# A change to a kernel

A Trainium2 kernel in Tile. Each change is traced through the code before it is run; then its result is given, and at the end why.

## The inputs

From the reference program:

~~~python
kernel_name = 'mk_macaron_d1_jaxref_r4_f4f024'
~~~

The reference program's inputs, by name, type and shape:

~~~text
L0_attn_x: float32 [4, 2048, 256]
L0_attn_ln1_w: float32 [256]
L0_attn_qw: float32 [256, 256]
L0_attn_kw: float32 [256, 256]
L0_attn_vw: float32 [256, 256]
L0_attn_bw: float32 [256, 8]
L0_attn_aw: float32 [256, 8]
L0_attn_A_log: float32 [8]
L0_attn_dt_bias: float32 [8]
L0_attn_gw: float32 [256, 256]
L0_attn_onorm_w: float32 [32]
L0_attn_ow: float32 [256, 256]
L0_attn_ln2_w: float32 [256]
L0_attn_fcw: float32 [256, 1024]
L0_attn_pw: float32 [1024, 256]
L0_ffn_router_w: float32 [8, 256]
L0_ffn_wg: float32 [8, 256, 1024]
L0_ffn_wu: float32 [8, 256, 1024]
L0_ffn_wd: float32 [8, 1024, 256]
~~~

## The kernel

This version passes the check below. Parts that the changes do not touch are left out, as marked.

~~~python
from contextlib import ExitStack
import numpy as np
import concourse.bass as bass
import concourse.tile as tile
from concourse import mybir
from concourse._compat import with_exitstack
F32 = mybir.dt.float32
BF16 = mybir.dt.bfloat16
I32 = mybir.dt.int32
AF = mybir.ActivationFunctionType
ALU = mybir.AluOpType
AX = mybir.AxisListType
PSUM = bass.MemoryType.PSUM
DRAM = bass.MemoryType.DRAM
P = 128
B = 4
C = 32
GC = 4
D = 256
H = 8
HD = 32
E = 8
FF = 1024
LN_EPS = 1e-5
RMS_EPS = 1e-6
RSQRT_MAGIC = float(0x5F3759DF)
_COLS = {}
_W = 0
for _n, _w in (
    ("ident", P), ("blk", P), ("after", P), ("upto", P), ("prior", P), ("mle", C), ("eye", C), ("rev8", E),
    ("before", P), ("iota", P), ("below", C),
):
    _COLS[_n] = (_W, _W + _w)
    _W += _w
_KEPT = _COLS["before"][0]
_PLACE = _W
_PLACES = 64
_FIND = _W + 4 * _PLACES
_STEPS = 60
_FINDS = 2 * P + E + _STEPS
def constants():
    p = np.arange(P)
    b, t = p // C, p % C
    same = b[:, None] == b[None, :]
    c = {
        "ident": np.eye(P),
        "blk": same,
        "before": same & (t[:, None] < t[None, :]),
        "after": same & (t[:, None] > t[None, :]),
# ... lines 50 to 57 left out
    out = np.zeros((P, _FIND + _FINDS), np.float32)
    for n, (lo, hi) in _COLS.items():
        out[:, lo:hi] = c[n]
    ch = np.arange(_PLACES)[None, :]
# ... lines 62 to 66 left out
    steps = [k << b for b in range(28, -1, -2) for k in range(4)]
    find = (
        p[:, None] // k == p[None, :] // k, p[:, None] < p[None, :], p[:, None] == k * np.arange(E),
        np.broadcast_to(np.array(steps, np.int32).view(np.float32), (P, _STEPS)),
    )
    out[:, _FIND:] = np.concatenate(find, axis=1)
    return out
def bc(ap, axes, shape):
    for a in axes:
        ap = ap.unsqueeze(a)
    return ap.to_broadcast(list(shape))
@with_exitstack
def macaron_kernel(
    ctx: ExitStack,
    tc: tile.TileContext,
    x, ln1_w, qw, kw, vw, bw, aw, A_log, dt_bias, gw, onorm_w, ow, ln2_w, fcw, pw,
    router_w, wg, wu, wd, consts, out,
):
    nc = tc.nc
    T = x.shape[1]
    NCH = T // C
    NG = NCH // GC
    N = B * T
    CAP = max(1, int(1.25 * N / E))
    NT = -(-CAP // P)
    HC = NCH // 2
    assert NT * P == CAP and NCH == _PLACES
    xf, outf = (a.rearrange("b t d -> (b t) d") for a in (x, out))
    cpool = ctx.enter_context(tc.tile_pool(name="consts", bufs=1))
    dram = ctx.enter_context(tc.tile_pool(name="scratch", bufs=1, space=DRAM))
    cst = cpool.tile([P, _KEPT], F32, name="cst")
    nc.sync.dma_start(out=cst, in_=consts[:, :_KEPT])
    K = {n: cst[:, lo:hi] for n, (lo, hi) in _COLS.items() if hi <= _KEPT}
    ident = K["ident"]
    before16 = cpool.tile([P, P], BF16, name="before16")
    blk16 = cpool.tile([P, P], BF16, name="blk16")
    iota16 = cpool.tile([P, P], BF16, name="iota16")
    ident16 = cpool.tile([P, P], BF16, name="ident16")
    below16 = cpool.tile([P, C], BF16, name="below16")
    with tc.tile_pool(name="cst_b", bufs=1) as bp:
        brief = bp.tile([P, _W - _KEPT], F32, name="cst_b")
        nc.sync.dma_start(out=brief, in_=consts[:, _KEPT:_W])
        for n, dst in (("before", before16), ("iota", iota16), ("below", below16)):
            nc.vector.tensor_copy(dst, brief[:, _COLS[n][0] - _KEPT : _COLS[n][1] - _KEPT])
        nc.vector.tensor_copy(blk16, K["blk"])
        nc.vector.tensor_copy(ident16, K["ident"])
    rw = cpool.tile([P, 2, E], F32, name="rw")
    with tc.tile_pool(name="rwp", bufs=1) as rp, tc.tile_pool(name="rwps", bufs=1, space=PSUM) as rps:
        rw_raw = rp.tile([E, D], F32, name="rw_raw")
        nc.sync.dma_start(out=rw_raw, in_=router_w)
        rwt = rps.tile([P, 2, E], F32, name="rwt")
        for k in range(2):
            nc.tensor.transpose(rwt[:, k, :], rw_raw[:, k * P : (k + 1) * P], ident[:E, :E])
        nc.vector.tensor_copy(rw, rwt)
    def rsqrt(pool, y, a, n, tag):
        half = pool.tile([P, n], F32, tag=f"rsq_h{tag}", name="rsq_h")
        w = pool.tile([P, n], F32, tag=f"rsq_w{tag}", name="rsq_w")
        nc.vector.tensor_scalar(y.bitcast(I32), a.bitcast(I32), -0.5, RSQRT_MAGIC, ALU.mult, ALU.add)
        nc.vector.tensor_scalar(half, a, -0.5, None, ALU.mult)
        for _ in range(3):
            nc.vector.tensor_tensor(w, y, y, ALU.mult)
            nc.vector.tensor_tensor(w, w, half, ALU.mult)
            nc.vector.scalar_tensor_tensor(y, w, 1.5, y, ALU.add, ALU.mult)
    def load_group(xt, g, rows):
        for b in range(B):
            r0 = b * T + g * GC * C
            nc.sync.dma_start(
                out=xt[b * C : (b + 1) * C, :, :],
                in_=rows[r0 : r0 + GC * C, :].rearrange("(c t) d -> t c d", t=C),
            )
    def store_group(rows, xt, g):
        for b in range(B):
            r0 = b * T + g * GC * C
            nc.sync.dma_start(
                out=rows[r0 : r0 + GC * C, :].rearrange("(c t) d -> t c d", t=C),
                in_=xt[b * C : (b + 1) * C, :, :],
            )
    def top2(pool, logits, W):
        n = logits.shape[1]
        TE = [P, n, E]
        def t(shape, name):
            return pool.tile(shape, F32, tag=f"t2_{name}", name=name)
# ... lines 149 to 157 left out
        for k in range(2):
# ... lines 159 to 164 left out
            if k == 0:
                nc.vector.scalar_tensor_tensor(pr, ohk, -2.0, pr, ALU.mult, ALU.add)
            oh.append(ohk)
            mk.append(mxk)
        den = t([P, n], "den")
        nc.vector.tensor_tensor(den, mk[0], mk[1], ALU.add)
# ... lines 171 to 176 left out
    def first_norm(brief, W, xn_d):
        MC = 8
        xc, nc_ = (a.rearrange("(p c) d -> p c d", p=P) for a in (xf, xn_d))
        logits = brief.tile([P, NCH, E], F32, name="logits")
        with tc.tile_pool(name="in", bufs=3) as ip, tc.tile_pool(name="in_t", bufs=3, space=PSUM) as tps, tc.tile_pool(
            name="in_l", bufs=2, space=PSUM
        ) as lps:
            some = [MC // 2] * 2
            c0 = 0
            for IC in some + [MC] * ((NCH - 2 * MC) // MC) + some:
                xt = ip.tile([P, MC, D], F32, name="xt_in")[:, :IC, :]
                nc.sync.dma_start(out=xt, in_=xc[:, c0 : c0 + IC, :])
                st = ip.tile([P, MC, 6], F32, name="in_st")
                mv = ip.tile([P, MC, 2], F32, name="in_mv")[:, :IC, :]
# ... lines 191 to 193 left out
                ve = ip.tile([P, MC], F32, name="in_ve")[:, :IC]
                nc.vector.tensor_scalar(ve, mv[:, :, 1], LN_EPS, None, ALU.add)
                r = ip.tile([P, MC], F32, name="in_r")[:, :IC]
                rsqrt(ip, r, ve, IC, "in")
                nm = ip.tile([P, MC], F32, name="in_nm")[:, :IC]
                nc.vector.scalar_tensor_tensor(nm, mv[:, :, 0], -1.0, r, ALU.mult, ALU.mult)
                xn = ip.tile([P, MC, D], F32, name="in_xn")[:, :IC, :]
                for c in range(IC):
                    if c % 2:
                        nc.scalar.activation(
                            xn[:, c, :], xt[:, c, :], AF.Identity, scale=r[:, c : c + 1], bias=nm[:, c : c + 1]
                        )
                    else:
                        nc.vector.tensor_scalar(
                            xn[:, c, :], xt[:, c, :], mv[:, c, 0:1], r[:, c : c + 1], ALU.subtract, ALU.mult
                        )
                nc.sync.dma_start(out=nc_[:, c0 : c0 + IC, :], in_=xn)
                pl = lps.tile([P, MC, E], F32, name="pl_in")[:, :IC, :]
                for c in range(0, IC, 2):
                    tp = tps.tile([P, 2, 2, P], F32, name="tp_in")
                    for i in range(2):
                        for k in range(2):
                            nc.tensor.transpose(tp[:, i, k, :], xn[:, c + i, k * P : (k + 1) * P], ident)
                    xnT = ip.tile([P, 2, 2, P], F32, name="in_xnT")
                    nc.scalar.copy(xnT, tp)
                    for i in range(2):
                        for k in range(2):
                            nc.tensor.matmul(
                                pl[:, c + i, :], xnT[:, i, k, :], rw[:, k, :], start=(k == 0), stop=(k == 1)
                            )
                nc.scalar.copy(logits[:, c0 : c0 + IC, :], pl)
                c0 += IC
                if c0 % (2 * MC) == 0:
# ... lines 227 to 229 left out
    def load_expert(wp, e):
        wg_e = wp.tile([P, 2, FF], F32, name="wg_e")
        wu_e = wp.tile([P, 2, FF], F32, name="wu_e")
        wd_e = wp.tile([P, FF // P, D], F32, name="wd_e")
        behind(nc.sync.dma_start(out=wg_e, in_=wg[e].rearrange("(k p) f -> p k f", p=P)))
        behind(nc.sync.dma_start(out=wu_e, in_=wu[e].rearrange("(k p) f -> p k f", p=P)))
        behind(nc.sync.dma_start(out=wd_e, in_=wd[e].rearrange("(k p) d -> p k d", p=P)))
        return wg_e, wu_e, wd_e
    def route(brief, m, W, wp, ready):
        aM = brief.tile([P, E, NCH], BF16, name=f"aM_{m}")
        bM = brief.tile([P, E, NCH], BF16, name=f"bM_{m}")
        wM = [brief.tile([P, E, NCH], BF16, name=f"wM{k}_{m}") for k in range(3)]
        assert NCH <= 256
        ET = [P, E, NCH]
        by_row = m == 1
        with tc.tile_pool(name=f"route{m}", bufs=1) as rp, tc.tile_pool(
            name=f"route_b{m}", bufs=2
        ) as rb, tc.tile_pool(name=f"route_ps{m}", bufs=1, space=PSUM) as ps, tc.tile_pool(
            name=f"route_pb{m}", bufs=2, space=PSUM
        ) as psb:
            find = rp.tile([P, _FINDS], F32, name="find")
            nc.sync.dma_start(out=find, in_=consts[:, _FIND:])
            expert16 = rp.tile([P, P], BF16, name="expert16")
            nc.vector.tensor_copy(expert16, find[:, :P])
            ahead16 = rp.tile([P, P], BF16, name="ahead16")
            nc.vector.tensor_copy(ahead16, find[:, P : 2 * P])
            first = find[:, 2 * P : 2 * P + E]
            steps = find[:, 2 * P + E :].bitcast(I32)
            ones16 = rp.tile([P, P], BF16, name="ones16")
            nc.vector.memset(ones16, 1.0)
            on = rp.tile([P, 2, E, NCH], F32, name="on")
            nc.gpsimd.memset(on, 1.0)
            nc.gpsimd.memset(on[:, :, :, 0:1], 0.0)
            rest = W
            for k in range(3):
                nc.scalar.copy(wM[k], rest)
                if k < 2:
                    less = rp.tile(ET, F32, name=f"less{k}")
# ... lines 268 to 270 left out
            WL = rp.tile([P, N // 16], F32, name="WL")
            nc.sync.dma_start(out=WL, in_=wl_d.rearrange("e (k p) c -> (e k) (p c)", k=P // E))
            ready.extend(load_expert(wp, e) for e in range(2))
            if by_row:
                for c in range(0, N, N // 8):
                    behind(nc.sync.dma_start(out=x1_d[c : c + N // 8, :], in_=xf[c : c + N // 8, :]))
            tl = rp.tile([P, 1], I32, name="tl")
            nc.vector.memset(tl, 0)
            for n in range(_STEPS // 4):
                cand = rb.tile([P, 4], I32, tag="cand", name="cand")
# ... lines 281 to 283 left out
                cnt = rb.tile([P, 3], F32, tag="cnt", name="cnt")
                for k in range(3):
                    over = rb.tile([P, N // 16], BF16, tag="over", name="over")
# ... lines 287 to 290 left out
                cnt16 = rb.tile([P, 3], BF16, tag="cnt16", name="cnt16")
                nc.vector.tensor_scalar(cnt16, cnt, -256.0, None, ALU.add)
                pc = psb.tile([P, 3], F32, tag="pc", name="pc")
                nc.tensor.matmul(pc, expert16, cnt16, start=True, stop=True)
                nc.vector.scalar_tensor_tensor(
                    cand[:, 1:].bitcast(F32), pc, float(CAP - 256 * P // E), cand[:, 1:].bitcast(F32),
                    ALU.is_ge, ALU.mult,
                )
                tl = rb.tile([P, 1], I32, tag="tl", name="tl")
                nc.vector.tensor_reduce(tl.bitcast(F32), cand.bitcast(F32), AX.X, ALU.max)
            PE3 = [P, 3, E]
            t3 = rp.tile(PE3, BF16, name="t3")
            tf = [rp.tile([P, E], F32, name=f"tf{k}") for k in range(2)]
# ... lines 304 to 308 left out
            p3 = psb.tile(PE3, F32, tag="pc", name="p3")
            nc.tensor.matmul(
                p3.rearrange("p k e -> p (k e)"), ones16, t3.rearrange("p k e -> p (k e)"), start=True, stop=True
            )
            thr = rp.tile([P, E], F32, name="thr")
            nc.vector.tensor_reduce(thr, p3.rearrange("p k e -> p e k"), AX.X, ALU.add)
            above = rp.tile(ET, F32, name="above")
            equal = rp.tile(ET, BF16, name="equal")
            upto = rp.tile([P, 2, E, NCH], F32, name="upto")
            eq_c = rp.tile(ET, F32, name="eq_c")
# ... lines 319 to 321 left out
            if by_row:
                nc.scalar.copy(eq_c, equal)
            else:
                pt = psb.tile(ET, F32, tag="pc", name="pt")
                nc.tensor.matmul(pt.rearrange(flat), blk16, equal.rearrange(flat), start=True, stop=True)
                nc.scalar.copy(eq_c, pt)
            nc.vector.tensor_tensor(above, W, thr_b, ALU.is_gt)
            if not by_row:
                pe = psb.tile(ET, F32, tag="pc", name="pe")
                nc.tensor.matmul(pe.rearrange(flat), before16, equal.rearrange(flat), start=True, stop=True)
            for k, x_ in enumerate((above, eq_c)):
                nc.vector.tensor_tensor_scan(
# ... lines 334 to 336 left out
            last16 = rp.tile([P, E], BF16, name="last16")
            nc.vector.tensor_copy(last16, upto[:, 0, :, NCH - 1])
            last_e = rp.tile([P, E], BF16, name="last_e")
            last = rp.tile([P, E], F32, name="last")
            po = ps.tile(PE3, F32, name="po")
            nc.tensor.matmul(po[:, 0, :], ahead16, last16, start=True, stop=True)
            nc.tensor.matmul(po[:, 1, :], ones16, last16, start=True, stop=True)
            if by_row:
                nc.vector.tensor_copy(last_e, upto[:, 1, :, NCH - 1])
                nc.tensor.matmul(po[:, 2, :], ahead16, last_e, start=True, stop=True)
            else:
                nc.vector.tensor_copy(last, upto[:, 1, :, NCH - 1])
                nc.tensor.matmul(po[:, 2, :], K["prior"], last, start=True, stop=True)
            nc.vector.tensor_tensor(eq_c, upto[:, 1], eq_c, ALU.subtract)
            if not by_row:
                nc.vector.tensor_tensor(eq_c, eq_c, pe, ALU.add)
            off = rp.tile(PE3, F32, name="off")
            nc.vector.tensor_copy(off, po)
            more = rp.tile([P, E], F32, name="more")
            nc.vector.scalar_tensor_tensor(more, off[:, 1], -float(CAP), off[:, 2], ALU.add, ALU.add)
            nc.vector.tensor_tensor(eq_c, eq_c, bc(more, [2], ET), ALU.add)
            kept = rp.tile(ET, F32, name="kept")
            nc.vector.scalar_tensor_tensor(kept, eq_c, 0.0, equal, ALU.is_lt, ALU.mult)
            nc.vector.scalar_tensor_tensor(kept, eq_c, float(CAP + 1), kept, ALU.add, ALU.mult)
            pm = rp.tile(ET, F32, name="pm")
# ... lines 362 to 364 left out
            pmi = rp.tile(ET, I32, name="pmi")
            nc.vector.tensor_scalar(pmi, pm, -1.0, None, ALU.add)
            ai = rp.tile(ET, I32, name="ai")
            nc.vector.tensor_scalar(ai, pmi, P - 1, None, ALU.bitwise_and)
            nc.vector.tensor_copy(aM, ai)
            bi = rp.tile(ET, I32, name="bi")
# ... lines 371 to 373 left out
    def places(rp, m):
        lo = _PLACE + 2 * (m - 1) * NCH
        place = rp.tile([P, 2 * NCH], F32, name="place")
        nc.sync.dma_start(out=place, in_=consts[:, lo : lo + 2 * NCH])
        place16 = rp.tile([P, 2, NCH], BF16, name="place16")
        nc.vector.tensor_copy(place16.rearrange("p a c -> p (a c)"), place)
        return place16
    def experts(m, wp, ready, place16, aM, bM, wM, xn_d, acc):
        with tc.tile_pool(name=f"ex{m}", bufs=2) as ep, tc.tile_pool(name=f"ex_g{m}", bufs=4) as gp, tc.tile_pool(
            name=f"ex_ps{m}", bufs=2, space=PSUM
        ) as ps, tc.tile_pool(name=f"ex_p1{m}", bufs=1, space=PSUM) as ps1:
            for e in range(E):
                wg_e, wu_e, wd_e = ready[e] if e < len(ready) else load_expert(wp, e)
                bb = ep.tile([P, NCH, 5, NT], BF16, name="bb")
                SH = [P, NCH, NT]
                one = ep.tile(SH, BF16, name="one")
                nc.vector.tensor_tensor(
                    one, bc(bM[:, e, :], [2], SH), bc(iota16[:, :NT], [1], SH), ALU.is_equal
                )
                for k, of in enumerate((place16[:, 0], place16[:, 1], *(w[:, e, :] for w in wM))):
                    nc.vector.tensor_tensor(bb[:, :, k, :], one, bc(of, [2], SH), ALU.mult)
                pi = ps1.tile([P, 5, NT], F32, name="pi")
                for hf in range(NCH // HC):
                    oa = ep.tile([P, HC, P], BF16, name="oa")
                    nc.vector.tensor_tensor(
                        oa, bc(aM[:, e, hf * HC : (hf + 1) * HC], [2], [P, HC, P]),
                        bc(iota16, [1], [P, HC, P]), ALU.is_equal,
                    )
                    for c in range(HC):
                        cc = hf * HC + c
                        nc.tensor.matmul(pi, oa[:, c, :], bb[:, cc, :, :], start=(cc == 0), stop=(cc == NCH - 1))
                pis = ep.tile([P, 5, NT], F32, name="pis")
                nc.vector.tensor_copy(pis, pi)
                idx = ep.tile([P, NT], I32, name="idx")
                nc.vector.scalar_tensor_tensor(idx, pis[:, 0, :], float(P), pis[:, 1, :], ALU.mult, ALU.add)
                ws = ep.tile([P, NT], F32, name="ws")
                nc.vector.tensor_tensor(ws, pis[:, 3, :], pis[:, 4, :], ALU.add)
                nc.vector.tensor_tensor(ws, ws, pis[:, 2, :], ALU.add)
                xT = ep.tile([P, 2, CAP], F32, name="xT")
                for t in range(NT):
                    xg = gp.tile([P, D], F32, name="xg")
                    nc.gpsimd.indirect_dma_start(
                        out=xg, out_offset=None, in_=xn_d[:],
                        in_offset=bass.IndirectOffsetOnAxis(ap=idx[:, t : t + 1], axis=0),
                    )
                    tp = ps1.tile([P, 2, P], F32, name="tpx")
                    for k in range(2):
                        nc.tensor.transpose(tp[:, k, :], xg[:, k * P : (k + 1) * P], ident)
                    nc.vector.tensor_copy(xT[:, :, t * P : (t + 1) * P], tp)
                for t0 in range(0, NT, 4):
                    nt = min(4, NT - t0)
                    n = nt * P
                    cols = slice(t0 * P, t0 * P + n)
                    hT = ep.tile([P, FF // P, 4 * P], F32, name="hT")
                    for f in range(FF // P):
                        fs = slice(f * P, (f + 1) * P)
                        pg = ps.tile([P, 4 * P], F32, name="pg")
                        pu = ps.tile([P, 4 * P], F32, name="pu")
                        for k in range(2):
                            nc.tensor.matmul(pg[:, :n], wg_e[:, k, fs], xT[:, k, cols], start=(k == 0), stop=(k == 1))
                        for k in range(2):
                            nc.tensor.matmul(pu[:, :n], wu_e[:, k, fs], xT[:, k, cols], start=(k == 0), stop=(k == 1))
                        sg = ep.tile([P, 4 * P], F32, name="sg")
                        nc.scalar.activation(sg[:, :n], pg[:, :n], AF.Silu)
                        nc.vector.tensor_tensor(hT[:, f, :n], sg[:, :n], pu[:, :n], ALU.mult)
                    for t in range(t0, t0 + nt):
                        po = ps.tile([P, D], F32, name="po")
                        for f in range(FF // P):
                            nc.tensor.matmul(
                                po, hT[:, f, (t - t0) * P : (t - t0 + 1) * P], wd_e[:, f, :],
                                start=(f == 0), stop=(f == FF // P - 1),
                            )
                        eo = gp.tile([P, D], F32, name="eo")
                        nc.scalar.activation(eo, po, AF.Identity, scale=ws[:, t : t + 1])
                        nc.gpsimd.indirect_dma_start(
                            out=acc[:], out_offset=bass.IndirectOffsetOnAxis(ap=idx[:, t : t + 1], axis=0),
                            in_=eo, in_offset=None, compute_op=ALU.add,
                        )
    def attention(x1_d, logits, xn_d, x2_d):
        GH = GC * H
        CH = [P, GC, H]
        CHI = [P, GC, H, C]
        HF = C // 2
        with ExitStack() as st:
            def pool(name, bufs, **kw):
                return st.enter_context(tc.tile_pool(name=f"at_{name}", bufs=bufs, **kw))
            wp, p1, p2, p3, p4 = pool("w", 1), pool("1", 1), pool("2", 2), pool("3", 3), pool("4", 4)
            p5, p6 = pool("5", 5), pool("6", 6)
            pv = pool("v", 12)
            pj = pool("pj", 2, space=PSUM)
            tpp = pool("tp", 2, space=PSUM)
            mp = pool("m", 2, space=PSUM)
            chp = pool("ch", 2, space=PSUM)
            wk = wp.tile([P, 2, 4 * D], F32, name="wk")
# ... lines 468 to 471 left out
            wba = wp.tile([P, 2, 2 * H], F32, name="wba")
            for j, w in enumerate((bw, aw)):
                nc.sync.dma_start(out=wba[:, :, j * H : (j + 1) * H], in_=w.rearrange("(k p) f -> p k f", p=P))
            wo = wp.tile([P, 2, D], F32, name="wo")
            nc.sync.dma_start(out=wo, in_=ow.rearrange("(k p) f -> p k f", p=P))
            wf = wp.tile([P, 2, FF], F32, name="wf")
            nc.sync.dma_start(out=wf, in_=fcw.rearrange("(k p) f -> p k f", p=P))
            wpj = wp.tile([P, FF // P, D], F32, name="wpj")
            nc.sync.dma_start(out=wpj, in_=pw.rearrange("(k p) d -> p k d", p=P))
            n1 = wp.tile([P, 2], F32, name="n1")
            n2 = wp.tile([P, 2], F32, name="n2")
# ... lines 483 to 485 left out
            on = wp.tile([P, 1], F32, name="on")
# ... lines 487 to 493 left out
            nA = wp.tile([P, H], F32, name="nA")
# ... lines 495 to 497 left out
            dtb = wp.tile([P, H], F32, name="dtb")
            nc.sync.dma_start(out=dtb, in_=dt_bias.partition_broadcast(P))
            def by_sequence(out, lhsT, rhs, first):
                for b in range(B):
                    q = slice(b * C, (b + 1) * C)
                    nc.tensor.matmul(
                        out[q], lhsT[q], rhs[q], start=first, stop=True, skip_group_check=True
                    )
            def newton(p, y, a, n, tag):
                w = p.tile([P, n], F32, tag=f"nw_{tag}", name="nw")
                nc.vector.tensor_scalar(y.bitcast(I32), a.bitcast(I32), -0.5, RSQRT_MAGIC, ALU.mult, ALU.add)
                for half, add in ((-3 / 16, 9 / 16), (64 / 9, -10 / 3)):
                    nc.vector.scalar_tensor_tensor(w, y, half, y, ALU.mult, ALU.mult)
                    nc.vector.tensor_tensor(w, w, a, ALU.mult)
                    nc.vector.scalar_tensor_tensor(w if add < 0 else y, w, add, w if add < 0 else y, ALU.add, ALU.mult)
                nc.vector.scalar_tensor_tensor(y, w, 5.0, y, ALU.add, ALU.mult)
            def stats(xt, c, mv):
                sx = p4.tile([P, 6], F32, tag="ln_st", name="ln_st")
                nc.vector.bn_stats(sx, xt[:, c, :])
                nc.vector.bn_aggr(mv[:, c, :], sx)
            def transposed(src, dst):
                tp = tpp.tile([P, 2, P], F32, tag="tp", name="tp")
                for k in range(2):
                    nc.tensor.transpose(tp[:, k, :], src[:, k * P : (k + 1) * P], ident)
                with urgent():
                    nc.scalar.copy(dst, tp)
            def urgent():
                return tc.high_priority(offset=2000)
            def first():
                return tc.high_priority(offset=1000)
            live = {}
            def stage_load(g):
                G = live[g] = {}
                xt = G["xt"] = p5.tile([P, GC, D], F32, tag="xt", name="xt")
                load_group(xt, g, x1_d)
                mv = G["mv"] = p6.tile([P, GC, 2], F32, tag="mv", name="mv")
                yield 0, 6
# ... lines 535 to 537 left out
                vv = p5.tile([P, 2, GC], F32, tag="vv", name="vv")
                r = G["r"] = p6.tile([P, 2, GC], F32, tag="r", name="r")
# ... lines 540 to 542 left out
                nm = G["nm"] = p6.tile([P, GC], F32, tag="nm", name="nm")
                nc.vector.scalar_tensor_tensor(nm, mv[:, :, 0], -1.0, r[:, 0, :], ALU.mult, ALU.mult)
                yield 0, 0.4, False, 1.8
            def stage_proj(g):
                G = live[g]
                xt, mv, r = G["xt"], G["mv"], G["r"]
                kq = G["kq"] = p2.tile([P, GC, 2, H, HD], F32, tag="kq", name="kq")
                ba = G["ba"] = p2.tile([P, GC, 2, H], F32, tag="ba", name="ba")
                vg = G["vg"] = []
                yield 0, 0.2
                for c in range(GC):
                    hh = p3.tile([P, D], F32, tag="hh", name="hh")
# ... lines 555 to 558 left out
                    hT = p3.tile([P, 2, P], F32, tag="hT", name="hT")
                    transposed(hh, hT)
                    yield 0.25, 0.7
                    vg.append(pv.tile([P, 2, H, HD], F32, tag="vg", name="vg"))
                    for j, dst in ((0, kq[:, c]), (1, vg[c])):
                        pp = pj.tile([P, 2 * D], F32, tag="pj", name="pp")
                        for k in range(2):
                            nc.tensor.matmul(
                                pp, hT[:, k, :], wk[:, k, j * 2 * D : (j + 1) * 2 * D],
                                start=(k == 0), stop=(k == 1),
# ... lines 569 to 573 left out
                    pb = tpp.tile([P, 2 * H], F32, tag="tp", name="pb")
                    for k in range(2):
                        nc.tensor.matmul(pb, hT[:, k, :], wba[:, k, :], start=(k == 0), stop=(k == 1))
                    nc.scalar.copy(ba[:, c].rearrange("p a h -> p (a h)"), pb)
                    yield 0.4, 0
            def stage_prep(g):
                G = live[g]
                kq, ba = G["kq"], G["ba"]
                be = p2.tile(CH, F32, tag="be", name="be")
                nc.scalar.activation(be, ba[:, :, 0, :], AF.Exp, scale=-1.0)
                za = p1.tile(CH, F32, tag="za", name="za")
                ea = p1.tile(CH, F32, tag="ea", name="ea")
# ... lines 586 to 588 left out
                nc.scalar.activation(ea, ea, AF.Exp)
                yield 0, 1.2, False, 0.4, True
                with first():
                    nc.vector.tensor_scalar(be, be, 1.0, None, ALU.add)
                    nc.vector.reciprocal(be, be)
                with first():
                    sa = p1.tile(CH, F32, tag="sa", name="sa")
                    nc.vector.tensor_scalar(sa, ea, 2.0, None, ALU.add)
                    nc.vector.reciprocal(sa, sa)
                    nc.vector.tensor_tensor(sa, sa, ea, ALU.mult)
                yield 0, 0.3, False, 1.2, True
                with first():
                    s2 = p1.tile(CH, F32, tag="s2", name="s2")
                    nc.vector.tensor_tensor(s2, sa, sa, ALU.mult)
                    qa = p1.tile(CH, F32, tag="qa", name="qa")
                    nc.vector.tensor_scalar(qa, s2, 1.0 / 15, None, ALU.mult)
                for o in (13, 11, 9, 7, 5, 3):
                    with first():
                        nc.vector.scalar_tensor_tensor(qa, qa, 1.0 / o, s2, ALU.add, ALU.mult)
                    if o == 9:
                        yield 0, 0.2, False, 0.9, True
                with first():
                    nc.vector.scalar_tensor_tensor(qa, qa, 1.0, sa, ALU.add, ALU.mult)
                    nc.vector.tensor_scalar(za, za, 0.0, None, ALU.max)
                    nc.vector.scalar_tensor_tensor(za, qa, 2.0, za, ALU.mult, ALU.add)
                    gg = p1.tile(CH, F32, tag="gg", name="gg")
                    nc.vector.tensor_tensor(gg, za, bc(nA, [1], CH), ALU.mult)
                yield 0, 0.2, False, 1.4, True
                gm = p1.tile(CHI, F32, tag="gm", name="gm")
                for c in range(GC):
                    nc.gpsimd.tensor_tensor(gm[:, c], bc(gg[:, c], [2], [P, H, C]), bc(K["mle"], [1], [P, H, C]), ALU.mult)
                ss = p1.tile([P, GC, 2, H], F32, tag="ss", name="ss")
                for c in range(GC):
                    sq = p3.tile([P, 2, H, C], F32, tag="kqT", name="sq")
# ... lines 623 to 628 left out
                pe = tpp.tile([P, 2, GH], F32, tag="tp", name="pe")
                ggf = gg.rearrange("p c h -> p (c h)")
                nc.tensor.matmul(pe[:, 0, :], K["upto"], ggf, start=True, stop=True)
                nc.tensor.matmul(pe[:, 1, :], K["blk"], ggf, start=True, stop=True)
                eG = p2.tile([P, 2, GC, H], F32, tag="eG", name="eG")
                nc.scalar.activation(eG.rearrange("p a c h -> p a (c h)"), pe, AF.Exp)
                ed = p1.tile([P, GH, C], F32, tag="ed", name="ed")
                for i in range(2):
                    hs = slice(i * GH // 2, (i + 1) * GH // 2)
                    pd = mp.tile([P, GH // 2, C], F32, tag="m", name="pd")
# ... lines 639 to 647 left out
                rk = G["rk"] = p4.tile([P, GC, 2, H], F32, tag="rk", name="rk")
# ... lines 649 to 656 left out
                KP = G["KP"] = p2.tile([P, GC, H, 2, C], F32, tag="KP", name="KP")
                WQD = G["WQD"] = p2.tile([P, GC, H, 3, C], F32, tag="WQD", name="WQD")
                A = p1.tile([P, GC, H, C], F32, tag="A", name="A")
# ... lines 660 to 662 left out
                for c in range(GC + 1):
                    if c < GC:
                        kqT.append(p3.tile([P, 2, H, C], F32, tag="kqT", name="kqT"))
# ... lines 666 to 674 left out
                    pg = mp.tile([P, H, 2, C], F32, tag="m", name="pgk")
# ... lines 676 to 684 left out
                X = p1.tile([P, C * C], F32, tag="gm", name="X")
# ... lines 686 to 703 left out
                for j in range(1, C - 1):
                    n = C - 1 - j
                    tm = p1.tile([P, C * C // 4], F32, tag="tm", name="tm")
# ... lines 707 to 719 left out
                XT = G["XT"] = p2.tile([P, GC, H, C], F32, tag="XT", name="XT")
# ... lines 721 to 725 left out
                for c in range(GC):
                    pW = mp.tile([P, H, C], F32, tag="m", name="pW")
# ... lines 728 to 732 left out
            def stage_chain(g):
                G = live[g]
                vg, XT, WQD, KP = (G[n] for n in ("vg", "XT", "WQD", "KP"))
                HH = H // 2
                xt, r, nm = (G[n] for n in ("xt", "r", "nm"))
                O = p1.tile([P, GC, H, HD], F32, tag="O", name="O")
                os_ = p1.tile([P, GC, H], F32, tag="os", name="os_")
                for c in range(GC):
                    pc = [chp.tile([P, HH, 3, C], F32, tag="ch", name="pc") for _ in range(2)]
# ... lines 742 to 747 left out
                    for f in range(2):
                        for i in range(HH):
                            by_sequence(pc[f][:, i], live["S", f][:, i, :], WQD[:, c, f * HH + i], False)
                        Z.append(p2.tile([P, HH, C], F32, tag=f"Z{f}", name="Z"))
# ... lines 752 to 754 left out
                    for f in range(2):
                        for i in range(HH):
                            by_sequence(pc[f][:, i, 1:], Z[f][:, i, :], KP[:, c, f * HH + i], False)
                        OS = p2.tile([P, HH, 2, C], F32, tag=f"S{f}", name="OS")
# ... lines 759 to 763 left out
                    so = p2.tile([P, H, HD], F32, tag="so", name="so")
# ... lines 765 to 771 left out
                ro = p2.tile(CH, F32, tag="ro", name="ro")
# ... lines 773 to 778 left out
                x1 = G["x1"] = p2.tile([P, GC, D], F32, tag="x1", name="x1")
                sx = G["sx"] = p2.tile([P, GC], F32, tag="sx", name="sx")
                for c in range(GC):
# ... lines 782 to 784 left out
                    oT = p3.tile([P, 2, P], F32, tag="hT", name="oT")
# ... lines 786 to 790 left out
                    pp = tpp.tile([P, D], F32, tag="tp", name="ppo")
                    for k in range(2):
                        nc.tensor.matmul(pp, oT[:, k, :], wo[:, k, :], start=(k == 0), stop=(k == 1))
                    with urgent():
                        nc.vector.scalar_tensor_tensor(x1[:, c, :], pp, 0.5, x1[:, c, :], ALU.mult, ALU.add)
                    junk = p2.tile([P, D], F32, tag="so", name="junk")
                    nc.scalar.activation(junk, x1[:, c, :], AF.Square, accum_out=sx[:, c : c + 1])
                    yield 0.86, 0.2, False, 0.42, True
            def stage_out(g):
                G = live[g]
                xt, x1, sx = (G[n] for n in ("xt", "x1", "sx"))
                nc.vector.tensor_scalar(sx, sx, 1.0 / D, RMS_EPS, ALU.mult, ALU.add)
                rx = p2.tile([P, GC], F32, tag="rx", name="rx")
                newton(p2, rx, sx, GC, "x")
                for c in range(GC):
                    nc.gpsimd.tensor_tensor(xt[:, c, :], xt[:, c, :], x1[:, c, :], ALU.add)
                yield 0, 1.2, False, 1.8
                mv = p2.tile([P, GC, 2], F32, tag="mv2", name="mv2")
                for c0 in range(0, GC, 2):
                    hT2 = p2.tile([P, 2, 2 * P], F32, tag="hT2", name="hT2")
                    for i in range(2):
                        c = c0 + i
                        hh = p3.tile([P, D], F32, tag="hh", name="hh2")
# ... lines 814 to 817 left out
                    mT = p1.tile([P, FF // P, 2 * P], F32, tag="mT", name="mT")
                    for f in range(0, FF // P, 2):
                        pm_ = pj.tile([P, 2, 2 * P], F32, tag="pj", name="pm_")
                        for i in range(2):
                            for k in range(2):
                                nc.tensor.matmul(
                                    pm_[:, i, :], wf[:, k, (f + i) * P : (f + i + 1) * P], hT2[:, k, :],
                                    start=(k == 0), stop=(k == 1),
# ... lines 826 to 830 left out
                    for i in range(2):
                        c = c0 + i
                        py = pj.tile([P, D], F32, tag="pj", name="py")
                        for f in range(FF // P):
                            nc.tensor.matmul(
                                py, mT[:, f, i * P : (i + 1) * P], wpj[:, f, :],
                                start=(f == 0), stop=(f == FF // P - 1),
                            )
                            if f % 2 == 1 and f < FF // P - 1:
                                yield 0.86, 0
                        with urgent():
# ... lines 842 to 845 left out
                ve = p2.tile([P, GC], F32, tag="ve", name="ve")
                nc.vector.tensor_scalar(ve, mv[:, :, 1], LN_EPS, None, ALU.add)
                r3 = p2.tile([P, GC], F32, tag="r3", name="r3")
                newton(p2, r3, ve, GC, "r")
                nm3 = p2.tile([P, GC], F32, tag="nm3", name="nm3")
                nc.vector.scalar_tensor_tensor(nm3, mv[:, :, 0], -1.0, r3, ALU.mult, ALU.mult)
                yield 0, 0.5, False, 1.6
                xn = p1.tile([P, GC, D], F32, tag="xn", name="xn")
                for c in range(GC):
# ... lines 855 to 858 left out
                    xnT = p3.tile([P, 2, P], F32, tag="hT", name="xnT")
                    transposed(xn[:, c, :], xnT)
                    yield 0.25, 0.7
                    pl = tpp.tile([P, E], F32, tag="tp", name="pl")
                    for k in range(2):
                        nc.tensor.matmul(pl, xnT[:, k, :], rw[:, k, :], start=(k == 0), stop=(k == 1))
                    nc.scalar.copy(logits[:, g * GC + c, :], pl)
                    yield 0.4, 0.3
                store_group(xn_d, xn, g)
                del live[g]
            plans = {}
            def weave(stages, period):
                now = since = 0.0
                small = False
                last = len(stages) - 1
                taken = set()
                def vector(t, work, urgent):
                    n, k = round(10 * work), round(10 * t)
                    while n > 0:
# ... lines 878 to 889 left out
                while done[last] < NG - 1:
                    for i, (begin, n, stage, held) in enumerate(stages):
                        g = done[i] + 1
                        if todo[i] or g == NG or (i and done[i - 1] < g):
                            continue
                        if all(done[j] >= g - b for j, b in held):
                            known = plans.get(stage)
                            todo[i] = [now, 0.0, n, stage(g), known, plans.setdefault(stage, []), 0]
                    ready = [i for i, t in enumerate(todo) if t and t[0] <= now]
                    if not ready:
                        now = min(t[0] for t in todo if t)
                        continue
                    turn = small if now - since < (1.6 if small else 2.4) else not small
                    def rank(i):
                        t = todo[i]
                        coming = t[4][t[6]] if t[4] and t[6] < len(t[4]) else (0, 0, False)
                        due = (done[i] + 1 + stages[i][0]) * period + t[1]
                        return bool(coming[0]) and 1 + (coming[2] != turn), due
                    i = min(ready, key=rank)
                    t = todo[i]
                    step = next(t[3], None)
                    if step is None:
                        todo[i] = None
                        done[i] += 1
                        continue
                    pe, wait, is_small, work, urgent = (*step, *(False, 0, False)[len(step) - 2 :])
                    step = (pe, wait + work, is_small)
                    if t[4] is None:
                        t[5].append(step)
                    t[6] += 1
                    if step[0] and is_small != small:
                        small, since = not small, now
                        now += 0.2
                    now += step[0]
                    begin = now if step[0] else t[0]
                    end = vector(begin, work, urgent)
                    t[0] = (begin if urgent is None else end) + wait
                    total = sum(x[0] + x[1] for x in t[4]) if t[4] else t[2]
                    t[1] += (step[0] + step[1]) / total * t[2]
            for f in range(2):
                live["S", f] = p2.tile([P, H // 2, 2, C], F32, tag=f"S{f}", name="S0")[:, :, 1]
# ... lines 931 to 937 left out
            )
            with tc.manual_schedule(engines={mybir.EngineType.PE}):
                weave(stages, 78)
    keep = ctx.enter_context(tc.tile_pool(name="keep", bufs=1))
    xn1 = dram.tile([N, D], F32, name="xn1")
    xn2 = dram.tile([N, D], F32, name="xn2")
    x1_d = dram.tile([N, D], F32, name="x1_d")
    wl_d = dram.tile([E, P, NCH], F32, name="wl_d")
    with tc.tile_pool(name="brief1", bufs=1) as brief:
        W = brief.tile([P, E, NCH], F32, name="W1")
        first_norm(brief, W, xn1)
        with tc.tile_pool(name="ex_w1", bufs=2) as wp, tc.tile_pool(name="place1", bufs=1) as rp:
            ready, place16 = [], places(rp, 1)
            found = route(brief, 1, W, wp, ready)
            experts(1, wp, ready, place16, *found, xn1, x1_d)
    logits2 = keep.tile([P, NCH, E], F32, name="logits2")
    attention(x1_d, logits2, xn2, outf)
    with tc.tile_pool(name="brief2", bufs=1) as brief:
        W = brief.tile([P, E, NCH], F32, name="W2")
        with tc.tile_pool(name="top2", bufs=1) as pool:
            top2(pool, logits2, W)
        with tc.tile_pool(name="ex_w2", bufs=2) as wp, tc.tile_pool(name="place2", bufs=1) as rp:
            ready, place16 = [], places(rp, 2)
            found = route(brief, 2, W, wp, ready)
            experts(2, wp, ready, place16, *found, xn2, outf)
_INS = [
    "L0_attn_x", "L0_attn_ln1_w", "L0_attn_qw", "L0_attn_kw", "L0_attn_vw", "L0_attn_bw", "L0_attn_aw",
    "L0_attn_A_log", "L0_attn_dt_bias", "L0_attn_gw", "L0_attn_onorm_w", "L0_attn_ow", "L0_attn_ln2_w",
    "L0_attn_fcw", "L0_attn_pw", "L0_ffn_router_w", "L0_ffn_wg", "L0_ffn_wu", "L0_ffn_wd",
]
def kernel(**inputs):
# ... lines 969 to 973 left out
    for name, a in given:
        a = np.ascontiguousarray(a)
        arrays[f"in_{name}_dram"] = a
        args.append(
            nc.dram_tensor(f"in_{name}_dram", a.shape, mybir.dt.from_np(a.dtype), kind="ExternalInput").ap()
        )
    shape = tuple(inputs["L0_attn_x"].shape)
    out = nc.dram_tensor("out_0_dram", shape, F32, kind="ExternalOutput").ap()
# ... lines 982 to 986 left out
~~~

## The check

Each version is built for the chip and then run in the instruction-level simulator with its race detector on. The run must end, and the outputs must be finite and agree with the reference within bounds. A version can fail by a data race, a semaphore race, a deadlock, NaN or inf, wrong values, a read of memory that it has not written, or a refusal by the build. The simulator fills memory that was never written with NaN and refuses most reads of bytes that still belong to an earlier tile. Tile gives a tile its slot at its first write; tiles of one tag take their slots in the order in which the code first writes them, while other ready work may be reordered; a deadlock over slots is found when the kernel is built.

## Change 1, to the kernel above

~~~diff
--- before.py
+++ after.py
@@ -89,7 +89,7 @@
     N = B * T
     CAP = max(1, int(1.25 * N / E))
     NT = -(-CAP // P)
-    HC = NCH // 2
+    HC = NCH // 4
     assert NT * P == CAP and NCH == _PLACES
     xf, outf = (a.rearrange("b t d -> (b t) d") for a in (x, out))
     cpool = ctx.enter_context(tc.tile_pool(name="consts", bufs=1))
@@ -382,8 +382,8 @@
         with tc.tile_pool(name=f"ex{m}", bufs=2) as ep, tc.tile_pool(name=f"ex_g{m}", bufs=4) as gp, tc.tile_pool(
             name=f"ex_ps{m}", bufs=2, space=PSUM
         ) as ps, tc.tile_pool(name=f"ex_p1{m}", bufs=1, space=PSUM) as ps1:
-            for e in range(E):
-                wg_e, wu_e, wd_e = ready[e] if e < len(ready) else load_expert(wp, e)
+            slots = {}
+            def one_hot(e):
                 bb = ep.tile([P, NCH, 5, NT], BF16, name="bb")
                 SH = [P, NCH, NT]
                 one = ep.tile(SH, BF16, name="one")
@@ -392,16 +392,22 @@
                 )
                 for k, of in enumerate((place16[:, 0], place16[:, 1], *(w[:, e, :] for w in wM))):
                     nc.vector.tensor_tensor(bb[:, :, k, :], one, bc(of, [2], SH), ALU.mult)
-                pi = ps1.tile([P, 5, NT], F32, name="pi")
+                parts = []
                 for hf in range(NCH // HC):
-                    oa = ep.tile([P, HC, P], BF16, name="oa")
+                    oa = ep.tile([P, HC, P], BF16, name="oa", bufs=4)
                     nc.vector.tensor_tensor(
                         oa, bc(aM[:, e, hf * HC : (hf + 1) * HC], [2], [P, HC, P]),
                         bc(iota16, [1], [P, HC, P]), ALU.is_equal,
                     )
-                    for c in range(HC):
-                        cc = hf * HC + c
-                        nc.tensor.matmul(pi, oa[:, c, :], bb[:, cc, :, :], start=(cc == 0), stop=(cc == NCH - 1))
+                    parts.append(oa)
+                slots[e] = bb, parts
+            def find(e):
+                bb, parts = slots[e]
+                pi = ps1.tile([P, 5, NT], F32, name="pi")
+                for c in range(NCH):
+                    nc.tensor.matmul(
+                        pi, parts[c // HC][:, c % HC, :], bb[:, c, :, :], start=(c == 0), stop=(c == NCH - 1)
+                    )
                 pis = ep.tile([P, 5, NT], F32, name="pis")
                 nc.vector.tensor_copy(pis, pi)
                 idx = ep.tile([P, NT], I32, name="idx")
@@ -410,20 +416,34 @@
                 nc.vector.tensor_tensor(ws, pis[:, 3, :], pis[:, 4, :], ALU.add)
                 nc.vector.tensor_tensor(ws, ws, pis[:, 2, :], ALU.add)
                 xT = ep.tile([P, 2, CAP], F32, name="xT")
-                for t in range(NT):
-                    xg = gp.tile([P, D], F32, name="xg")
-                    nc.gpsimd.indirect_dma_start(
-                        out=xg, out_offset=None, in_=xn_d[:],
-                        in_offset=bass.IndirectOffsetOnAxis(ap=idx[:, t : t + 1], axis=0),
-                    )
-                    tp = ps1.tile([P, 2, P], F32, name="tpx")
-                    for k in range(2):
-                        nc.tensor.transpose(tp[:, k, :], xg[:, k * P : (k + 1) * P], ident)
-                    nc.vector.tensor_copy(xT[:, :, t * P : (t + 1) * P], tp)
+                slots[e] = idx, ws, xT
+            def gather(e, t):
+                idx, ws, xT = slots[e]
+                xg = gp.tile([P, D], F32, name="xg")
+                nc.gpsimd.indirect_dma_start(
+                    out=xg, out_offset=None, in_=xn_d[:],
+                    in_offset=bass.IndirectOffsetOnAxis(ap=idx[:, t : t + 1], axis=0),
+                )
+                tp = ps1.tile([P, 2, P], F32, name="tpx")
+                for k in range(2):
+                    nc.tensor.transpose(tp[:, k, :], xg[:, k * P : (k + 1) * P], ident)
+                nc.scalar.copy(xT[:, :, t * P : (t + 1) * P], tp)
+            one_hot(0)
+            find(0)
+            for t in range(4):
+                gather(0, t)
+            for e in range(E):
+                wg_e, wu_e, wd_e = ready[e] if e < len(ready) else load_expert(wp, e)
+                idx, ws, xT = slots[e]
+                more = {(0, 2 * i): (0, 4 + i) for i in range(NT - 4)} if e == 0 else {}
+                if e + 1 < E:
+                    more |= {(1, 4 + 2 * i): (e + 1, i) for i in range(6)}
+                    more |= {(2, 4 * i): (e + 1, 6 + i) for i in range(NT - 6)}
                 for t0 in range(0, NT, 4):
                     nt = min(4, NT - t0)
                     n = nt * P
                     cols = slice(t0 * P, t0 * P + n)
+                    print("blk", e, t0, FF, NT, sorted(more.items()))
                     hT = ep.tile([P, FF // P, 4 * P], F32, name="hT")
                     for f in range(FF // P):
                         fs = slice(f * P, (f + 1) * P)
@@ -436,6 +456,10 @@
                         sg = ep.tile([P, 4 * P], F32, name="sg")
                         nc.scalar.activation(sg[:, :n], pg[:, :n], AF.Silu)
                         nc.vector.tensor_tensor(hT[:, f, :n], sg[:, :n], pu[:, :n], ALU.mult)
+                        if (t0 // 4, f) in more:
+                            gather(*more[t0 // 4, f])
+                    if t0 == 0 and e + 1 < E:
+                        one_hot(e + 1)
                     for t in range(t0, t0 + nt):
                         po = ps.tile([P, D], F32, name="po")
                         for f in range(FF // P):
@@ -449,6 +473,8 @@
                             out=acc[:], out_offset=bass.IndirectOffsetOnAxis(ap=idx[:, t : t + 1], axis=0),
                             in_=eo, in_offset=None, compute_op=ALU.add,
                         )
+                    if t0 == 0 and e + 1 < E:
+                        find(e + 1)
     def attention(x1_d, logits, xn_d, x2_d):
         GH = GC * H
         CH = [P, GC, H]
@@ -949,7 +975,8 @@
         with tc.tile_pool(name="ex_w1", bufs=2) as wp, tc.tile_pool(name="place1", bufs=1) as rp:
             ready, place16 = [], places(rp, 1)
             found = route(brief, 1, W, wp, ready)
-            experts(1, wp, ready, place16, *found, xn1, x1_d)
+            if True:
+                experts(1, wp, ready, place16, *found, xn1, x1_d)
     logits2 = keep.tile([P, NCH, E], F32, name="logits2")
     attention(x1_d, logits2, xn2, outf)
     with tc.tile_pool(name="brief2", bufs=1) as brief:
@@ -959,7 +986,8 @@
         with tc.tile_pool(name="ex_w2", bufs=2) as wp, tc.tile_pool(name="place2", bufs=1) as rp:
             ready, place16 = [], places(rp, 2)
             found = route(brief, 2, W, wp, ready)
-            experts(2, wp, ready, place16, *found, xn2, outf)
+            if True:
+                experts(2, wp, ready, place16, *found, xn2, outf)
 _INS = [
     "L0_attn_x", "L0_attn_ln1_w", "L0_attn_qw", "L0_attn_kw", "L0_attn_vw", "L0_attn_bw", "L0_attn_aw",
     "L0_attn_A_log", "L0_attn_dt_bias", "L0_attn_gw", "L0_attn_onorm_w", "L0_attn_ow", "L0_attn_ln2_w",
~~~

### Trace

1. Hunks in order.
   - `HC = NCH // 4`: 16 in place of 32. The printed uses of `HC` are all in `experts`.
   - The loop head becomes `one_hot(e)`, which writes `bb`, `one` and four `oa` tiles (tag `oa`, `bufs=4`) and stores `bb` and the `oa` tiles in `slots[e]`.
   - `find(e)` runs 64 matmuls into `pi`, then writes `pis`, `idx`, `ws`. It creates `xT` and replaces `slots[e]`.
   - `gather(e, t)` does the indirect load into `xg`, two transposes into `tpx`, and the evacuation into `xT`, now by `nc.scalar.copy`.
   - A prologue runs `one_hot(0)`, `find(0)` and gathers 0 to 3.
   - A dictionary `more` maps (block, f) to a gather. A `print` is added.
   - In the f loop: `if (t0 // 4, f) in more: gather(...)`. In block 0: `one_hot(e + 1)` before the down projections and `find(e + 1)` after them.
   - Two `if True:` wrappers change nothing.

2. Numbers. `assert NT * P == CAP and NCH == _PLACES` gives NCH = 64, so T = 2048, N = 8192, CAP = int(1.25 * 8192 / 8) = 1280 and NT = 10. `FF = 1024` and P = 128 give `FF // P` = 8, so f runs from 0 to 7. Blocks are t0 = 0, 4, 8 with nt = 4, 4, 2.

3. `oa` space. Before: 2 slots of 32 * 128 * 2 = 8192 bytes, 16384 in all. Now: 4 slots of 16 * 128 * 2 = 4096 bytes, 16384 again. The other tiles keep their shapes, so no SBUF growth arises. PSUM: `ps` holds pg, pu, po at two banks each, and `ps1` holds `pi` and `tpx` at one each, which is 8 banks. This closes by the total.

4. Indexing in `find`. For c = 0: `parts[0][:, 0, :]` with `bb[:, 0]`. For c = 33: `parts[2][:, 1, :]`, written from `aM` columns 32 to 47, so column 33 is right. For c = 63: `parts[3][:, 15, :]`, column 63. Start falls at c = 0 and stop at c = 63 in one group on one bank. The sum is the earlier one.

5. Can slots of `oa`, `bb` or `idx` block each other? `one_hot(e + 1)` fills the four `oa` slots after `find(e)` has issued every matmul on the previous four, in code order. `bb` has two slots and the earlier reader is also `find`. `idx` and `ws` of e + 1 take the second slot, while the slot of e - 1 was last read in the last block of e - 1. These writes wait only for work that stands earlier in the code, so no cycle shows.

6. Is `nc.scalar.copy` from `tpx` legal? The PSUM page of the Trainium skill lists ScalarE as able to read PSUM, and the destination is SBUF. Tile tracks the pair transposes-to-copy by tile, and `tpx` has one slot, so the next transposes wait for the copy. This closes.

7. Is every column block of `xT` for expert 0 gathered? The prologue does `for t in range(4): gather(0, t)`, covering t = 0 to 3, columns 0 to 511. The rest comes from `more = {(0, 2 * i): (0, 4 + i) for i in range(NT - 4)}`, with i = 0 to 5:
   - (0, 0) to t = 4, (0, 2) to t = 5, (0, 4) to t = 6, (0, 6) to t = 7;
   - (0, 8) to t = 8, (0, 10) to t = 9.

   The lookup is `(t0 // 4, f) in more` with f at most 7. Keys (0, 8) and (0, 10) are never met. No other code calls `gather(0, 8)` or `gather(0, 9)`. So `xT[:, :, 1024:1280]` of expert 0 has no writer.

8. Is that region read? For e = 0, t0 = 8: `n` = 256, `cols = slice(1024, 1280)`, and `nc.tensor.matmul(pg[:, :n], wg_e[:, k, fs], xT[:, k, cols], ...)` reads exactly it, at f = 0, k = 0. Block 1 (t0 = 4) reads 512 to 1023, whose gathers 4 to 7 did stand in block 0, so blocks 0 and 1 of expert 0 are sound. The third block reads bytes that this tile never wrote.

9. The next expert. With e = 0, `more |= {(1, 4 + 2 * i): (1, i) for i in range(6)}` gives f keys 4, 6, 8, 10, 12, 14, and only 4 and 6 are met: gathers (1, 0) and (1, 1). `{(2, 4 * i): (1, 6 + i) for i in range(4)}` gives f keys 0, 4, 8, 12, and only 0 and 4 are met: gathers (1, 6) and (1, 7). Six of ten column blocks of `xT` are missing: 2, 3, 4, 5, 8, 9. Block 0 of expert 1 already reads columns 256 to 511 without a write. The same pattern holds for every later expert up to 7. The schedule fits a loop of 16 or more f steps, and the printed `FF` gives 8.

10. Could a different `FF` rescue it? `wg_e = wp.tile([P, 2, FF], F32)` and the f loop share the one constant `FF = 1024`, and the diff does not touch it. `print("blk", e, t0, FF, NT, ...)` only displays it.

11. What do the unwritten bytes hold? `xT` is an `ep` tile that gets its slot when its first gather copy writes it. `ep` opens after the `route` pools are closed, and earlier pools also used SBUF. Part of the slot may therefore hold bytes of an earlier tile, whose read the simulator refuses; otherwise it holds the NaN fill, which would pass through the matmul into `pg`. Either way the first bad event is a read of memory not written by its tile. For later experts the slot holds the previous expert's `xT`, so the read is again of another tile's bytes.

12. Remaining places. `find` in `experts` does not clash with the tile named `find` in `route`, which is a local of another function. The scatter-adds through `acc` keep their code order and `idx`. `ws` and `idx` of e are unpacked from `slots[e]` after `find(e)` replaced the pair, so names agree.

13. Forecast. The certain fault, on any schedule, is the missing gathers: expert 0, third block, reads `xT[:, :, 1024:1280]` unwritten, and later experts miss six blocks each. It should be reported as a read of never-written or stale memory; NaN on the way is the runner-up.

Verdict before the run: it reads memory that it has not written, or goes out of bounds (chance of passing: 2 in 100).

### Result

The version read memory that it had not written, or went out of bounds.

~~~text
RuntimeError: Attempt to read data for sbuf tensor xT_1534 (id: 340) accessed memory that's uninitialized
~~~

## Trying a fix

Steps 7 and 9 found this fault: keys with f above 7 are never met, so column blocks of `xT` have no writer. The message names such a tile, `xT_1534` (id 340), as uninitialized, without telling its expert or block. Every key needs f from 0 to 7.

~~~diff
--- before.py
+++ after.py
@@ -436,8 +436,8 @@
                 wg_e, wu_e, wd_e = ready[e] if e < len(ready) else load_expert(wp, e)
                 idx, ws, xT = slots[e]
-                more = {(0, 2 * i): (0, 4 + i) for i in range(NT - 4)} if e == 0 else {}
+                more = {(0, i): (0, 4 + i) for i in range(NT - 4)} if e == 0 else {}
                 if e + 1 < E:
-                    more |= {(1, 4 + 2 * i): (e + 1, i) for i in range(6)}
-                    more |= {(2, 4 * i): (e + 1, 6 + i) for i in range(NT - 6)}
+                    more |= {(1, 2 + i): (e + 1, i) for i in range(6)}
+                    more |= {(2, 2 * i): (e + 1, 6 + i) for i in range(NT - 6)}
                 for t0 in range(0, NT, 4):
                     nt = min(4, NT - t0)
~~~

Expert 0 gets gathers 4 to 9 at f = 0 to 5 of block 0. Each later expert gets 0 to 5 at f = 2 to 7 of block 1 and 6 to 9 at f = 0, 2, 4, 6 of block 2, so all ten stand before their readers. No tile grows. The remaining risk is a hidden slot deadlock, as more gathers now share `tpx` and the four `xg` slots; both wait only for earlier work, so a pass is likely. Chance of passing: 90 in 100.

The patched version passed the check.

The pass confirms that the keys now reach every column block of `xT` before its readers, and that the build finds no deadlock; the patched version was not run on a chip. The patch cures the fault. It keeps the gathers between the f steps and gives up only the wider spacing of the keys. The three changed key lines were run together, so none is proven alone. The code shows no other place to mend.

## Why change 1 failed

The deciding rule is that every column a matmul reads needs an issued write before it. A gather keyed on f is issued only if its key lies within the trips of the f loop. The rule comes from the code and the check's rule on memory that was never written.

A chip would be harmed too (not run): the matmuls take whatever those bytes hold, and the result is scaled by `ws` and added into `acc` at the rows that `idx` names.

The original kernel was protected by `for t in range(NT):`, which gathered all ten tiles unconditionally.

The trace in hindsight. Steps 7 and 8 decided it.

Step 11's "the slot holds the previous expert's `xT`" is false: `ep` has `bufs=2`, so expert 1 takes the other slot and an expert from 2 on reuses that of the expert two before.

The message calls the bytes that were read uninitialized. Step 11's claim that the NaN fill would pass through the matmul into `pg` did not come about: the run stopped at the read itself.

To carry over. When a full loop of loads is replaced by a table keyed on another loop's index, list the keys against that loop's trip count and confirm that every load is issued before its first reader.
